# A change to a kernel

A Trainium2 kernel in raw Bass. Each change is traced through the code before it is run; then its result is given, and at the end why.

## The inputs

From the reference program:

~~~python
kernel_name = 'mk_gnn_ffn_d2_gnn_r8_2711c7'
~~~

The reference program's inputs, by name, type and shape:

~~~text
x: float32 [12500, 256]
src: int32 [212500]
dst: int32 [212500]
L0_gnn_W: float32 [256, 256]
L0_gnn_att_src: float32 [4, 64]
L0_gnn_att_dst: float32 [4, 64]
L0_gnn_bias: float32 [256]
L0_ffn_Wr: float32 [256, 8]
L0_ffn_br: float32 [8]
L0_ffn_W1: float32 [8, 256, 256]
L0_ffn_b1: float32 [8, 256]
L0_ffn_g1: float32 [8, 256]
L0_ffn_be1: float32 [8, 256]
L0_ffn_m1: float32 [8, 256]
L0_ffn_v1: float32 [8, 256]
L0_ffn_W2: float32 [8, 256, 256]
L0_ffn_b2: float32 [8, 256]
L0_ffn_g2: float32 [8, 256]
L0_ffn_be2: float32 [8, 256]
L0_ffn_m2: float32 [8, 256]
L0_ffn_v2: float32 [8, 256]
L0_ffn_Wo: float32 [8, 256, 256]
L0_ffn_bo: float32 [8, 256]
L1_gnn_W: float32 [256, 256]
L1_gnn_att_src: float32 [8, 32]
L1_gnn_att_dst: float32 [8, 32]
L1_gnn_bias: float32 [256]
L1_gnn_gamma: float32 [256]
L1_gnn_beta: float32 [256]
L1_ffn_W_gat: float32 [256, 16]
L1_ffn_att_src: float32 [4, 4]
L1_ffn_att_dst: float32 [4, 4]
L1_ffn_b_gat: float32 [16]
L1_ffn_ln_gamma: float32 [16]
L1_ffn_ln_beta: float32 [16]
L1_ffn_W1: float32 [4, 256, 512]
L1_ffn_b1: float32 [4, 512]
L1_ffn_W2: float32 [4, 512, 256]
L1_ffn_b2: float32 [4, 256]
L1_ffn_edge_index: int32 [2, 131072]
~~~

## The kernel

This version passes the check below. Parts that the changes do not touch are left out, as marked.

~~~python
from contextlib import ExitStack
import concourse.bass as bass
from concourse import mybir
ALU = mybir.AluOpType
ACT = mybir.ActivationFunctionType
AX = mybir.AxisListType
F32 = mybir.dt.float32
I32 = mybir.dt.int32
P = 128
NODES, DIM = 12500, 256
NB = -(-NODES // P)
CHUNK = 4
# ... lines 13 to 17 left out
NODE_BITS = 14
NODE_MASK = (1 << NODE_BITS) - 1
KEY = 1 << 29
END = (1 << 30) - (1 << 15)
# ... lines 22 to 26 left out
HALF = 8
BODY = 2 * HALF
LOT = 4
SPAN = 32
class Ctx:
    def __init__(self, nc, stage):
        self.nc, self.stage, self.stack, self.sems = nc, stage, ExitStack(), []
    def __enter__(self):
        self.stack.__enter__()
        return self
    def __exit__(self, *e):
        if e[0] is None and self.sems:
            self.nc.all_engine_barrier()
            self.nc.clear_and_free_semaphores(self.sems)
            self.nc.all_engine_barrier()
        return self.stack.__exit__(*e)
    def sb(self, name, shape, dt=F32):
        return self.stack.enter_context(self.nc.sbuf_tensor(f"{self.stage}_{name}", list(shape), dt))
    def ps(self, name, shape, dt=F32):
        return self.stack.enter_context(self.nc.psum_tensor(f"{self.stage}_{name}", list(shape), dt))
    def sem(self, name):
        self.sems.append(self.nc.alloc_semaphore(f"{self.stage}_{name}"))
        return self.sems[-1]
def loop(eng, start, stop):
    return eng.bass.Fori(start, stop, engines=(eng.engine,), hint_back_edge=True)
class Link:
    def __init__(self, eng, sem, base=0):
        self.eng, self.sem, self.base, self.n = eng, sem, base, 0
    def on(self, eng):
        self.eng = eng
        return self
    def __call__(self, ins):
        self.n += 1
        ins.then_inc(self.sem, 1)
        self.eng.wait_ge(self.sem, self.base + self.n)
def make_constants(nc, c):
    K = {
        "ident": c.sb("ident", [P, P]), "ones": c.sb("ones", [P, P]),
        "iota": c.sb("iota", [P, P]), "iotai": c.sb("iotai", [P, P], I32),
        "low": c.sb("low", [P, 1]), "eps": c.sb("eps", [P, 1]), "bneps": c.sb("bneps", [P, 1]),
    }
    filled, shaped = c.sem("filled"), c.sem("shaped")
    with nc.Block() as block:
        @block.gpsimd
        def _(pool):
            nc.gpsimd.memset(K["ident"][:, :], 0.0).then_inc(filled, 1)
            nc.gpsimd.memset(K["ones"][:, :], 1.0).then_inc(filled, 1)
            nc.gpsimd.memset(K["low"][:, :], LOW)
            nc.gpsimd.memset(K["eps"][:, :], LN_EPS)
            nc.gpsimd.memset(K["bneps"][:, :], BN_EPS)
            nc.gpsimd.iota(K["iotai"][:, :], [[1, P]], base=0, channel_multiplier=0).then_inc(shaped, 1)
            pool.wait_ge(filled, 2)
            nc.gpsimd.affine_select(out=K["ident"][:, :], in_=K["ident"][:, :], compare_op=ALU.not_equal, fill=1.0,
                                    base=0, pattern=[[-1, P]], channel_multiplier=1).then_inc(shaped, 1)
        @block.vector
        def _(dve):
            dve.wait_ge(shaped, 2)
            nc.vector.tensor_copy(K["iota"][:, :], K["iotai"][:, :])
    return K
def sort_keys(nc, K, name, src, dst, keys, tag, own, tables):
    M = keys[0].shape[1]
    LB, PB = M.bit_length() - 1, P.bit_length() - 1
    E = src.shape[0]
    full = E // P
    rest = E - full * P
    edges = full + (rest > 0)
    owned = NB if own else 0
    assert M == 1 << LB and edges + owned <= M and M % 512 == 0 and PB == 7
    shift = NODE_BITS + (1 if own else 0)
    live = lambda block: -(-(edges + owned) // block) * block
    Q = M // 512
    local = LB * (LB + 1) // 2
    ahead = lambda j: local + sum(i + LB for i in range(1, j))
    with Ctx(nc, name) as c:
        srci, dsti = c.sb("srci", [P, edges], I32), c.sb("dsti", [P, edges], I32)
        node, head = c.sb("node", [P, NB], I32), c.sb("head", [P, NB], I32)
        rowno, sign = c.sb("rowno", [P, 1], I32), c.sb("sign", [P, 1])
        across = [c.ps(f"across{q}", [P, 4, P]) for q in range(Q)]
        tables.place(c)
        assert tables.SLOTS == PB and tables.LOT == 8
# ... lines 107 to 112 stand in the diff
                return v[:, :, 0:1, :], v[:, :, 1:2, :]
            v = t.rearrange("c h (x i l) -> c (h x) i l", i=4, l=1 << (j - 1))
            return v[:, :, 0:4:3, :], v[:, :, 1:3, :]
        columns = lambda t, q: t[:, 512 * q:512 * q + 512].rearrange("c (h p) -> c h p", p=P)
        with nc.Block() as block:
            @block.sync
            def _(sp):
                for ap, t in ((src, srci), (dst, dsti)):
                    sp.dma_start(t[:, 0:full], ap[0:full * P].rearrange("(p c) -> p c", p=P)).then_inc(loaded, 16)
                    if rest:
                        sp.dma_start(t[0:rest, full:full + 1],
                                     ap[full * P:E].rearrange("(p c) -> p c", c=1)).then_inc(loaded, 16)
                tables.load(sp)
            @block.gpsimd
# ... lines 127 to 132 stand in the diff
                tt, ts = nc.vector.tensor_tensor, nc.vector.tensor_scalar
                link = Link(dve, made)
                now, n = 0, 0
                def exchange(view):
                    nonlocal now, n
                    if n:
                        dve.wait_ge(stepped, 2 * n)
                    low, high = view(keys[now])
                    to_low, to_high = view(keys[1 - now])
                    tt(to_low, low, high, ALU.min).then_inc(stepped, 1)
                    tt(to_high, low, high, ALU.max).then_inc(stepped, 1)
                    now, n = 1 - now, n + 1
                def mirrored(width, block):
                    def view(t):
                        v = t[:, 0:width].rearrange("p (b s) -> p b s", s=block)
                        return v[:, :, 0:block // 2], v[:, :, block // 2:block][:, :, ::-1]
                    return view
                def apart(width, step):
                    def view(t):
# ... lines 152 to 160 stand in the diff
                if own:
                    link(ts(head[:, :], node[:, :], shift, KEY, ALU.logical_shift_left, ALU.bitwise_or))
                    link(tt(bits(keys[0])[:, edges:edges + NB], head[:, :], node[:, :], ALU.bitwise_or))
                dve.wait_ge(loaded, 64 if rest else 32)
                for a, b, r in ((0, full, P), (full, edges, rest)):
# ... lines 166 to 173 stand in the diff
                    for k in range(l - 2, -1, -1):
                        exchange(apart(width, 1 << k))
                    if l == LB - 2:
                        tables.count(dve, 0, 0)
                        tables.count(dve, 0, 1)
                tables.scale(dve, 0)
                own_moves = 0
                for j in range(1, PB + 1):
                    if j < PB:
                        tables.count(dve, j, 0)
                    for q in range(Q):
                        dve.wait_ge(turned, (j - 1) * 2 * Q + q + 1)
                        (keep, turn), (o_keep, o_turn) = flips(j, across[q][:, :, :]), flips(
                            j, columns(keys[1 - now], q))
                        nc.vector.tensor_copy(o_keep, keep).then_inc(moved, 1)
                        ts(o_turn, turn, -1.0, None, ALU.mult).then_inc(moved, 1)
                        own_moves += 2
                    now = 1 - now
                    dve.wait_ge(moved, own_moves)
                    for k in range(j - 1, -1, -1):
                        exchange(apart(M, 1 << k))
                    if j < PB:
                        tables.count(dve, j, 1)
                    for q in range(Q):
                        dve.wait_ge(turned, (j - 1) * 2 * Q + Q + q + 1)
                        nc.vector.tensor_copy(columns(keys[1 - now], q), across[q][:, :, :]).then_inc(moved, 1)
                        own_moves += 1
                    now = 1 - now
                    dve.wait_ge(moved, own_moves)
                    for k in range(LB - 1, -1, -1):
                        exchange(apart(M, 1 << k))
                        if k == LB // 2 and j < PB:
                            tables.scale(dve, j)
                dve.wait_ge(stepped, 2 * n)
                assert now == settled(M) and n == ahead(PB + 1)
            @block.scalar
            def _(act):
                tables.even(act)
            @block.tensor
            def _(pe):
                for j in range(1, PB + 1):
                    for there, at in ((0, place_of(LB, j)), (j, (place_of(LB, j) + 1 + j) % 2)):
                        pe.wait_ge(stepped, 2 * (ahead(j) + there))
                        for q in range(Q):
                            for h in range(4):
                                mm = nc.tensor.transpose(across[q][:, h, :],
                                                         keys[at][:, (4 * q + h) * P:(4 * q + h + 1) * P],
                                                         K["ident"][:, :])
                            mm.then_inc(turned, 1)
                    tables.multiply(pe, j - 1)
def place_of(LB, j):
    return (LB * (LB + 1) // 2 + sum(i + LB + 2 for i in range(1, j))) % 2
def settled(M):
    return place_of(M.bit_length() - 1, P.bit_length())
class FirstTables:
    SLOTS, LOT, STORES = 7, 8, 4
    def __init__(self, nc, K, name, xin, ws, table, ready):
        self.nc, self.K, self.name, self.ws, self.ready = nc, K, name, ws, ready
        self.xv, self.tv = (t.rearrange("(b p) d -> p b d", p=P) for t in (xin, table))
        self.N = table.shape[0] // P // 2
        self.pairs = [range(s * self.LOT, min(s * self.LOT + self.LOT, self.N)) for s in range(self.SLOTS)]
        assert self.pairs[-1].stop == self.N and len(self.pairs[-1]) > 0
        self.done = [p.stop for p in self.pairs]
    def place(self, c):
        L, C = self.LOT, self.ws.shape[2]
        self.x = [c.sb(f"x{s}", [P, 2, DIM]) for s in range(2 * L)]
        self.xn = [c.sb(f"xn{s}", [P, 2, DIM]) for s in range(L)]
        self.xT = [c.sb(f"xT{h}", [P, KC, 2, P]) for h in range(2)]
        self.rows = [c.sb(f"rows{s}", [P, 2, C]) for s in range(self.STORES)]
        self.stats = c.sb("stats", [P, 2 * L, 6])
        self.mv, self.sd, self.rstd, self.off = ([c.sb(f"{n}{h}", [P, 2 * L, w]) for h in range(2)]
                                                 for n, w in (("mv", 2), ("sd", 1), ("rstd", 1), ("off", 1)))
        self.xTp = [c.ps(f"xTp{h}", [P, KC, 2, P]) for h in range(2)]
        self.hp = [c.ps(f"hp{j}", [P, 512]) for j in range(2)]
        self.x_in = [c.sem(f"x_in{s}") for s in range(2 * L)]
        self.stored = [c.sem(f"stored{s}") for s in range(self.STORES)]
        (self.counted, self.var_ready, self.sd_ready, self.inverted, self.scaled, self.xn_ready, self.xT_ready,
         self.xT_copied, self.h_ready, self.h_copied) = (c.sem(n) for n in (
             "counted", "var_ready", "sd_ready", "inverted", "scaled", "xn_ready", "xT_ready", "xT_copied", "h_ready",
             "h_copied"))
# ... lines 254 to 361 left out
class RouterOrder:
    SLOTS, LOCAL, SEP, PIECES = 6, 4, 32, 7
    def __init__(self, nc, K, c, name, src, dst, sorted_keys, seps, firsts, start, count):
# ... lines 365 to 367 left out
        E = src.shape[0]
        M = self.M = E // P
        self.LB, self.PB = M.bit_length() - 1, P.bit_length() - 1
        assert E == P * M and M == 1 << self.LB and M == 2 * CHUNK * P and self.PB == 7
        SEP = self.SEP
        assert M == SEP * SEP and NB % self.PIECES == 0 and NB % 2 == 0
        self.chunks = self.LOCAL + 2 * self.PB
        words = c.sb(f"{name}words", [P, 4 * M])
        self.srci, self.dsti = (words[:, q * M:(q + 1) * M].bitcast(I32) for q in range(2))
        self.keys = [words[:, q * M:(q + 1) * M] for q in (3, 2)]
        self.rowno, self.sign = c.sb(f"{name}rowno", [P, 1], I32), c.sb(f"{name}sign", [P, 1])
# ... lines 379 to 386 left out
        (self.loaded, self.numbered, self.made, self.stepped, self.turn_ready, self.turned, self.moved, self.emptied,
         self.settled, self.kept, self.firsts_in, self.row_ready, self.seps_in, self.word_ready, self.words_in,
         self.ended, self.start_in) = (c.sem(name + n) for n in (
             "loaded", "numbered", "made", "stepped", "turn_ready", "turned", "moved", "emptied", "settled", "kept",
# ... lines 391 to 394 left out
    def keep(self, sp):
        sp.wait_ge(self.settled, 1)
        sp.dma_start(self.sorted_keys[0:1].rearrange("(p c) -> p c", p=1), self.lead[:, :]).then_inc(self.kept, 16)
        sp.dma_start(self.sorted_keys[1:1 + P * self.M].rearrange("(p c) -> p c", p=P),
                     self.keys[0][:, :].bitcast(I32)).then_inc(self.kept, 16)
        sp.dma_start(self.seps, self.sepc[:, :]).then_inc(self.kept, 16)
        with self.nc.allow_non_contiguous_dma("one word of each partition"):
            sp.dma_start(self.firsts.rearrange("(p c) -> p c", p=P), self.keys[0][:, 0:1]).then_inc(self.kept, 16)
# ... lines 403 to 408 left out
    def number(self):
        nc = self.nc
        nc.gpsimd.iota(self.rowno[:, :], [[0, 1]], base=0, channel_multiplier=1).then_inc(self.numbered, 1)
        nc.gpsimd.iota(self.target[:, :], [[P, NB]], base=1, channel_multiplier=1).then_inc(self.numbered, 1)
# ... lines 413 to 427 left out
    def turn(self, pe, banks, count):
        pe.wait_ge(self.turn_ready, count)
        for q, bank in enumerate(banks):
            for h in range(4):
                mm = self.nc.tensor.transpose(bank[:, h, :], self.keys[0][:, (4 * q + h) * P:(4 * q + h + 1) * P],
                                              self.K["ident"][:, :])
            mm.then_inc(self.turned, 1)
    def vector(self, dve, banks):
        nc, K, keys, M = self.nc, self.K, self.keys, self.M
        tt, ts = nc.vector.tensor_tensor, nc.vector.tensor_scalar
        link = Link(dve, self.made)
        stepped, moved, turned = self.stepped, self.moved, self.turned
        bits = lambda t: t[:, :].bitcast(I32)
# ... lines 441 to 461 left out
        nc.vector.memset(self.lead[:, :], END).then_inc(self.made, 1)
        nc.vector.memset(self.start[0:1, 0:1], 0.0).then_inc(self.made, 1)
        link.n = 2
        dve.wait_ge(self.made, 2)
        dve.wait_ge(self.numbered, 2)
        link(ts(self.target[:, :], self.target[:, :], NODE_BITS, KEY, ALU.logical_shift_left, ALU.bitwise_or))
        link(ts(self.rowno[:, :], self.rowno[:, :], 1, None, ALU.bitwise_and))
        link(nc.vector.tensor_copy(self.sign[:, :], self.rowno[:, :]))
        link(ts(self.sign[:, :], self.sign[:, :], -2.0, 1.0, ALU.mult, ALU.add))
        dve.wait_ge(self.loaded, 32)
        link(ts(self.dsti[:, :], self.dsti[:, :], NODE_BITS, KEY, ALU.logical_shift_left, ALU.bitwise_or))
        link(tt(bits(keys[1]), self.dsti[:, :], self.srci[:, :], ALU.bitwise_or))
        link(ts(keys[1][:, :], keys[1][:, :], self.sign[:, 0:1], None, ALU.mult))
        yield
        spent = 1
        for l in range(1, self.LB + 1):
            for k in range(l - 1, -1, -1):
                if k == l - 1:
                    exchange(*mirrored(keys[now], 1 << l), *mirrored(keys[1 - now], 1 << l))
                else:
                    exchange(*apart(keys[now], 1 << k), *apart(keys[1 - now], 1 << k))
# ... lines 483 to 485 left out
        assert now == 0
# ... lines 487 to 491 left out
        assert spent == self.SLOTS * self.LOCAL
        for j in range(1, self.PB + 1):
            now = j % 2
            for q, bank in enumerate(banks):
                dve.wait_ge(turned, turns + q + 1)
                (keep, turn), (o_keep, o_turn) = flips(j, bank[:, :, :]), flips(j, columns(keys[now], q))
# ... lines 498 to 501 left out
            for slot in range(1, 5):
                for k in range(j - max(2 * slot - 3, 0) - 1, max(j - 2 * slot, -1), -1):
                    exchange(*apart(keys[now], 1 << k), *apart(keys[1 - now], 1 << k))
                if slot == 4:
                    assert now == 0
# ... lines 507 to 509 left out
            for q, bank in enumerate(banks):
                dve.wait_ge(turned, turns + q + 1)
                nc.vector.tensor_copy(columns(keys[now], q), bank[:, :, :]).then_inc(moved, 1)
# ... lines 513 to 516 left out
            for k in range(self.LB - 1, -1, -1):
                exchange(*apart(keys[now], 1 << k), *apart(keys[1 - now], 1 << k))
                if k % 2 == 0 and k:
                    yield
            assert now == 0
# ... lines 522 to 524 left out
            else:
                link(nc.vector.tensor_copy(self.sepc[:, :], keys[0][:, ::self.SEP]))
# ... lines 527 to 536 left out
        assert self.PIECES < 2 * self.SLOTS
# ... lines 538 to 577 left out
class EdgeSums:
    G, LAG = 42, 1
    def __init__(self, nc, K, c, cols, H, F, table, sorted_keys, start, count, nodes, made, fill, rsum, endi, has):
# ... lines 581 to 587 left out
        assert self.REST > 0 and self.NG % 2 == 0
# ... lines 589 to 593 left out
        self.ad = c.sb("read", [P, most, H])
# ... lines 595 to 597 left out
        self.head0, self.base = c.sb("rehead0", [P, 1], I32), c.sb("rebase", [P, 1], I32)
# ... lines 599 to 601 left out
        (self.loaded, self.numbered, self.moved, self.ready, self.began_in, self.ad_in, self.piece, self.diff_ready,
         self.exp_ready, self.piece_done, self.kept) = (c.sem("re" + n) for n in (
             "loaded", "numbered", "moved", "ready", "began_in", "ad_in", "piece", "diff_ready", "exp_ready",
# ... lines 605 to 609 left out
        assert cols - -(-2 * (cols + 1) // X) >= 2 * self.G
# ... lines 611 to 619 left out
    def split_keys(self, dve):
        nc, cols, has, first, tmpn = self.nc, self.cols, self.has, self.first, self.tmpn
        dst, dstf, inner, before = self.dst, self.dstf, self.lone, self.run
        link = Link(dve, self.ready)
        ts, tt, copy = nc.vector.tensor_scalar, nc.vector.tensor_tensor, nc.vector.tensor_copy
# ... lines 625 to 627 left out
        link(ts(self.src[:, :], dst[:, 1:cols + 1], NODE_MASK, None, ALU.bitwise_and))
        link(ts(dst[:, :], dst[:, :], NODE_BITS, NODE_MASK, ALU.arith_shift_right, ALU.bitwise_and))
# ... lines 630 to 636 left out
        dve.wait_ge(self.numbered, 1)
        link(copy(self.goal[:, :], self.base[:, :]))
# ... lines 639 to 645 left out
        link(nc.vector.scalar_tensor_tensor(out=tmpn[:, :], in0=self.start[:, :], scalar=-1.0,
                                            in1=self.count[:, :], op0=ALU.add, op1=ALU.add))
        link(ts(tmpn[:, :], tmpn[:, :], 0.0, None, ALU.max))
        link(copy(self.endi[:, :], tmpn[:, :]))
        assert link.n == self.SPLIT
    def span(self, g):
        return (g * self.G, self.G if g < self.NG else self.REST)
    def fetch(self, pool):
        nc, G = self.nc, self.G
        nc.gpsimd.iota(self.base[:, :], [[0, 1]], base=0, channel_multiplier=self.cols).then_inc(self.numbered, 1)
# ... lines 656 to 679 left out
    def highs(self, dve, g, col, n, landed):
        nc, H, W, X = self.nc, self.H, self.W, self.X
        tt, ts, scan = nc.vector.tensor_tensor, nc.vector.tensor_scalar, nc.vector.tensor_tensor_scan
        link = Link(dve, self.piece, g * (self.HIGHS + self.SUMS))
# ... lines 684 to 696 left out
        link(nc.vector.scalar_tensor_tensor(out=score, in0=score, scalar=SLOPE, in1=score, op0=ALU.mult, op1=ALU.max))
# ... lines 698 to 707 left out
        assert link.n == self.HIGHS
    def sums(self, dve, g, col, n):
        nc, H, W, D = self.nc, self.H, self.W, self.D
        link = Link(dve, self.piece, g * (self.HIGHS + self.SUMS) + self.HIGHS)
# ... lines 712 to 724 left out
        assert link.n == self.SUMS
# ... lines 726 to 814 left out
def edge_layout(nc, K, name, keys, cols, sorted_keys, lay):
    M = keys.shape[1]
# ... lines 817 to 819 left out
    with Ctx(nc, name) as c:
        lead = c.sb("lead", [1, 1], I32)
        spread, below = c.sb("spread", [P, P]), c.sb("below", [P, M])
# ... lines 823 to 825 left out
        rows = c.sb("rows", [P, M])
# ... lines 827 to 842 left out
        (numbered, spread_ready, spread_turned, kept, row_ready, row_in, pos_ready, win_in, masks_ready, ready, turned,
         taken, stored, ch) = (c.sem(n) for n in (
             "numbered", "spread_ready", "spread_turned", "kept", "row_ready", "row_in", "pos_ready", "win_in",
# ... lines 846 to 851 left out
        with nc.Block() as block:
            @block.sync
            def _(sp):
                sp.dma_start(sorted_keys[1:1 + P * M].rearrange("(p c) -> p c", p=P), keys[:, :].bitcast(I32))\
# ... lines 856 to 869 left out
            def _(pool):
                nc.gpsimd.iota(blockno[:, :], [[0, 1]], base=0, channel_multiplier=1).then_inc(numbered, 1)
                nc.gpsimd.iota(tilei[:, :], [[1, KB]], base=0, channel_multiplier=KB).then_inc(numbered, 1)
# ... lines 873 to 882 left out
            def _(dve):
                link = Link(dve, ch)
                tt, ts, stt = nc.vector.tensor_tensor, nc.vector.tensor_scalar, nc.vector.scalar_tensor_tensor
                link(nc.vector.memset(lead[:, :], END))
                link(nc.vector.tensor_copy(spread[:, :], keys[:, 0:1].to_broadcast([P, P])))
                dve.sem_inc(spread_ready, 1)
                dve.wait_ge(numbered, 2)
# ... lines 890 to 895 left out
                link(ts(at[:, :], row[:, :], float(M), None, ALU.mult))
# ... lines 897 to 931 left out
                link(ts(dsti[:, :, :], win[:, :, :], NODE_BITS + 1, NODE_MASK, ALU.arith_shift_right, ALU.bitwise_and))
                link(nc.vector.tensor_copy(dstf[:, :, :], dsti[:, :, :]))
                link(ts(win[:, :, :], win[:, :, :], NODE_MASK, None, ALU.bitwise_and))
# ... lines 935 to 961 left out
def sum_messages(nc, K, name, tiles, H, table, lay, acc, arena, beside):
    W, R, D, G, T = DIM + H, DIM + 2 * H, DIM // H, H // 4, SPAN
    N = tiles // T
    LOTS, LEAD, BANKS, RING = T // LOT, 4, 4, 4
    HEAD = T // 2
    STEPS = 19
    WC, AC = slice(DIM, DIM + H), slice(DIM, DIM + 2 * H)
    assert tiles % T == 0 and N % 2 == 0 and H % 4 == 0 and T % BANKS == 0 and LOTS % RING == 0
    with Ctx(nc, name) as c:
# ... lines 971 to 977 left out
        to = [c.sb(f"to{q}", [P, LOT, P]) for q in range(RING)]
# ... lines 979 to 996 left out
        with nc.Block() as block:
# ... lines 998 to 1048 left out
            def _(act):
                def rows_to(a, k, q, turn):
# ... lines 1051 to 1053 left out
                    for u in range(LOT):
                        ab = nc.scalar.activation(to[s][:, u, :], K["iota"][:, :], ACT.Abs,
# ... lines 1056 to 1094 left out
            def _(pe):
# ... lines 1096 to 1123 left out
                def early(a, k):
                    for u in range(HEAD):
# ... lines 1126 to 1128 left out
                def both(b, a, k):
                    turn_in(k)
                    for u in range(HEAD, T):
                        if u == HEAD + 15:
# ... lines 1133 to 1142 left out
                for u in range(HEAD, T):
                    add_up(1, N - 1, u)
            @block.vector
            def _(dve):
# ... lines 1147 to 1234 left out
                            op0=ALU.add, op1=ALU.add).then_inc(weighed, 1)
                    elif s == 12:
                        done(14)
                        stt(out=wide(score[:, :, :, :]), in0=wide(score[:, :, :, :]), scalar=SLOPE,
                            in1=wide(score[:, :, :, :]), op0=ALU.mult, op1=ALU.max).then_inc(weighed, 1)
                        stt(out=fixc[:, :], in0=fixc[:, :], scalar=SLOPE, in1=fixc[:, :], op0=ALU.mult, op1=ALU.max)\
                            .then_inc(weighed, 1)
                    elif s == 13:
                        done(16)
                        tt(low[:, :, :], score[:, 0, :, :], score[:, 1, :, :], ALU.subtract).then_inc(weighed, 1)
                        tt(fixc[:, :], fixc[:, :], score[:, 1, :, 0], ALU.subtract).then_inc(weighed, 1)
                    elif s == 14:
                        done(18)
                        ts(fixc[:, :], fixc[:, :], FLOOR, None, ALU.max).then_inc(weighed, 1)
                    elif s == 17:
                        dve.wait_ge(fix_exp, k + 1)
                        ts(fix[0:1, :], fix[0:1, :], -1.0, None, ALU.add).then_inc(fix_ready, 1)
                def blocks(a, u, n):
                    _, b = nc.values_load_multi_w_load_instructions(
                        blk[a][0:1, u:u + n], engines=[mybir.EngineType.DVE], min_val=0, max_val=NB - 1)
                    return b
                def message(a, k, u):
                    if u == 0:
                        dve.wait_ge(exp_ready, k + 1)
                    m = slot[a][:, u, 0:DIM].rearrange("p (h d) -> p h d", h=H)
                    tt(m, m, slot[a][:, u, WC].unsqueeze(2).to_broadcast([P, H, D]), ALU.mult).then_inc(msg_ready, 1)
                def add(k, u, b):
                    row = acc[:, bass.ds(b, 1), :].rearrange("p a c -> p (a c)")
                    dve.wait_ge(added, k * T + u + BANKS)
                    if u == 0:
                        dve.wait_ge(fixed, k + 1)
                        part = row[:, 0:DIM].rearrange("p (h d) -> p h d", h=H)
                        stt(out=part, in0=fixp[:, 0:H].unsqueeze(2).to_broadcast([P, H, D]), scalar=1.0, in1=part,
                            op0=ALU.add, op1=ALU.mult)
                        stt(out=row[:, WC], in0=fixp[:, 0:H], scalar=1.0, in1=row[:, WC],
                            op0=ALU.add, op1=ALU.mult).then_inc(corrected, 1)
                        dve.wait_ge(corrected, k + 1)
                    dve.wait_ge(summed, k * T + u + 1 + RING * LOT)
                    tt(row, row, sump[u % BANKS][:, 0:W], ALU.add).then_inc(added, 1)
                def early(a, k):
                    for u in range(HEAD):
                        message(a, k, u)
                        if u == 1:
                            weigh(17, a, k, None)
                        if u == LEAD:
                            b = blocks(a, 0, 2 * LOT)
                        elif u == LEAD + 2 * LOT:
                            b = blocks(a, 2 * LOT, LOT)
                        if u >= LEAD:
                            add(k, u - LEAD, b[(u - LEAD) % (2 * LOT)])
                def both(o, a, k, turn):
                    b = blocks(o, HEAD - LEAD, 2 * LOT)
                    for s in range(HEAD):
                        weigh(s, a, k, turn)
                        message(o, k - 1, HEAD + s)
                        if s == 2 * LOT:
                            b = blocks(o, HEAD - LEAD + 2 * LOT, 2 * LOT)
                        add(k - 1, HEAD - LEAD + s, b[s % (2 * LOT)])
                    b = blocks(o, T - LEAD, LOT)
                    for u in range(LEAD):
                        message(a, k, u)
                        if u == 1:
                            weigh(17, a, k, None)
                        add(k - 1, T - LEAD + u, b[u])
                    b = blocks(a, 0, 2 * LOT)
                    for u in range(LEAD, HEAD):
                        message(a, k, u)
                        if u == LEAD + 2 * LOT:
                            b = blocks(a, 2 * LOT, LOT)
                        add(k, u - LEAD, b[(u - LEAD) % (2 * LOT)])
                nc.vector.memset(acc[:, :, :], 0.0).then_inc(added, BANKS)
                nc.vector.memset(passb[:, :, T:T + 1], LOW).then_inc(cleared, 1)
                nc.vector.memset(over[:, 0, :, T:T + 1], LOW).then_inc(cleared, 1)
                nc.vector.memset(over[:, 1, :, T:T + 1], 0.0).then_inc(cleared, 1)
                dve.wait_ge(cleared, 3)
                for s in range(HEAD):
                    weigh(s, 0, 0, 0)
                early(0, 0)
                with loop(dve, 0, N // 2 - 1) as i:
                    both(0, 1, i * 2 + 1, i)
# ... lines 1315 to 1324 stand in the diff
    copied = c.sem("x_copied")
    zero = arena[:, 0:extra * DIM // 100]
    take = extra * DIM // 100
    blank = fill.rearrange("(p c) w -> p (c w)", p=P)
    part = blank.shape[1] // 8
    assert part <= take
    with Ctx(nc, "begin") as s:
        loaded, cleared, ch = s.sem("loaded"), s.sem("cleared"), s.sem("ch")
        work = []
        for w, att_src, att_dst, ws, at in layers:
            F = w.shape[1]
            att, prod = arena[:, take:take + 2 * F], arena[:, take + 2 * F:take + (2 + KC) * F]
            work.append((w, att_src, att_dst, ws, at, F, att.rearrange("p (q f) -> p q f", q=2),
                         prod.rearrange("p (k f) -> p k f", k=KC)))
            take += (2 + KC) * F
        with nc.Block() as block:
            @block.sync
            def _(sp):
                for w, att_src, att_dst, ws, at, F, att, prod in work:
                    sp.dma_start(ws[:, :, at:at + F], w.rearrange("(k p) f -> p k f", p=P)).then_inc(loaded, 16)
                    for q, a in enumerate((att_src, att_dst)):
                        sp.dma_start(att[:, q, :], a.rearrange("h d -> (h d)").partition_broadcast(P))\
                          .then_inc(loaded, 16)
                sp.dma_start(xp[0:NODES, :].rearrange("(a b) d -> a (b d)", a=100),
                             x.rearrange("(a b) d -> a (b d)", a=100)).then_inc(copied, 16)
                sp.wait_ge(cleared, 1)
                sp.dma_start(xp[NODES:ROWS, :].rearrange("(a b) d -> a (b d)", a=100), zero[0:100, :])\
                  .then_inc(copied, 16)
                for q in range(8):
                    sp.dma_start(blank[:, q * part:(q + 1) * part], zero[:, 0:part]).then_inc(copied, 16)
            @block.vector
            def _(dve):
                link = Link(dve, ch)
                nc.vector.memset(zero, 0.0).then_inc(cleared, 1)
                dve.wait_ge(loaded, 16 * 3 * len(work))
                for w, att_src, att_dst, ws, at, F, att, prod in work:
                    H = att_src.shape[0]
                    for q, o in ((0, 0 if at else F), (1, at + F if at else F + H)):
                        link(nc.vector.tensor_tensor(prod, ws[:, :, at:at + F],
                                                     att[:, q, :].unsqueeze(1).to_broadcast([P, KC, F]), ALU.mult))
                        link(nc.vector.tensor_reduce(ws[:, :, o:o + H], prod.rearrange("p k (h d) -> p k h d", h=H),
                                                     AX.X, ALU.add))
    return copied, 160
def node_tables(nc, K, name, xin, ws, table, keep):
    N, XS, HS = NB // 2, 4, 4
    assert NB % 2 == 0
    C, TW = ws.shape[2], table.shape[1]
    with Ctx(nc, name) as c:
        x = [c.sb(f"x{s}", [P, 2, DIM]) for s in range(XS)]
        xn = [c.sb(f"xn{h}", [P, 2, DIM]) for h in range(2)]
        xT = [c.sb(f"xT{h}", [P, KC, 2, P]) for h in range(2)]
        rows = [c.sb(f"rows{s}", [P, 2, C]) for s in range(HS)] if keep is None else []
        stats = [c.sb(f"stats{h}", [P, 2, 6]) for h in range(2)]
        mv = [c.sb(f"mv{h}", [P, 2, 2]) for h in range(2)]
        sd = [c.sb(f"sd{h}", [P, 2, 1]) for h in range(2)]
        rstd = [c.sb(f"rstd{h}", [P, 2, 1]) for h in range(2)]
        xTp = [c.ps(f"xTp{h}", [P, KC, 2, P]) for h in range(2)]
        hp = [[c.ps(f"hp{h}{j}", [P, 512]) for j in range(2)] for h in range(2)]
        (var_ready, sd_ready, scaled, xn_ready, xT_ready, xT_copied, h_ready, h_copied, counted) = (
            c.sem(n) for n in ("var_ready", "sd_ready", "scaled", "xn_ready", "xT_ready", "xT_copied", "h_ready",
                               "h_copied", "counted"))
        x_in = [c.sem(f"x_in{s}") for s in range(XS)]
        stored = [c.sem(f"stored{s}") for s in range(HS)]
        xv = xin.rearrange("(b p) d -> p b d", p=P)
        tv = table.rearrange("(b p) d -> p b d", p=P)
        made = lambda n: rows[n % HS][:, :, :] if keep is None else keep[:, 2 * n:2 * n + 2, :]
        with nc.Block() as block:
            @block.sync
            def _(sp):
                for n in range(N):
                    if n >= XS:
                        sp.wait_ge(xn_ready, n - XS + 1)
                    sp.dma_start(x[n % XS][:, :, :], xv[:, 2 * n:2 * n + 2, :]).then_inc(x_in[n % XS], 16)
            @block.vector
            def _(dve):
                def spread(n):
                    h = n % 2
                    if n >= 2:
                        dve.wait_ge(xn_ready, n - 1)
                    dve.wait_ge(x_in[n % XS], 16 * (n // XS + 1))
# ... lines 1405 to 1485 left out
def finish_and_route(nc, K, name, acc, H, xin, xout, bias, gamma, ws, table, keep, arena, beside, start, count, fill):
    D = DIM // H
    N, R = NB // 2, 4
    C, TW = ws.shape[2], table.shape[1]
    assert NB % 2 == 0 and TW == C
    with Ctx(nc, name) as c:
# ... lines 1492 to 1517 left out
        blocks = lambda d: d.rearrange("(b p) d -> p b d", p=P)
        xv, ov, tv = blocks(xin), blocks(xout), blocks(table)
# ... lines 1520 to 1721 left out
def mix_experts(nc, K, name, acc, H, bias, xin, xout, beta, lifted, w, order, spare):
# ... lines 1723 to 1729 left out
    with Ctx(nc, name) as c:
# ... lines 1731 to 1755 left out
        with nc.Block() as block:
# ... lines 1757 to 1774 left out
            def _(pool):
# ... lines 1776 to 1795 left out
                assert order.chunks + 6 == NCH - 1
# ... lines 1797 to 1911 left out
            def _(dve):
# ... lines 1913 to 1923 left out
                base = link.n
                part = lambda i, J: acc[:, bass.ds(i * CHUNK, J), 0:DIM]
                def normal(i, J=CHUNK):
# ... lines 1927 to 1939 left out
                    assert link.n == XLINKS
                def step(i, J, later, looped=False):
                    link = Link(dve, ch, i * LINKS + base)
# ... lines 1943 to 1980 left out
                    assert link.n == LINKS
                assert NE == order.SLOTS + 2
# ... lines 1983 to 1993 left out
                assert next(ordering, True)
# ... lines 1995 to 2015 left out
def expert_outputs(nc, K, name, xin, z, w, edges, room):
# ... lines 2017 to 2025 left out
    with Ctx(nc, name) as c:
# ... lines 2027 to 2040 left out
        with nc.Block() as block:
# ... lines 2042 to 2145 left out
            def _(dve):
# ... lines 2147 to 2150 left out
                def normal(i, J=CHUNK):
# ... lines 2152 to 2156 left out
                    assert link.n == LINKS
# ... lines 2158 to 2175 left out
                assert NE == 4
# ... lines 2177 to 2185 left out
def choose_and_sum(nc, K, name, rsum, endi, has, H, NE, asn, adn, hn, bias, gamma, beta, xin, z, out):
    F, X = H * NE, 2 * H + H * NE
    PARTS = ((0, 16), (16, 44), (44, NB))
    N, XS, YS = NB // 2, 8, 4
    REST = NODES - (NB - 1) * P
    assert NB % 2 == 0 and REST > 0 and all(a % 2 == 0 for a, _ in PARTS)
# ... lines 2192 to 2325 left out
                def add(n):
                    s = n % XS
                    dve.wait_ge(x_in[s], 32 * (n // XS + 1))
                    if n >= YS:
                        dve.wait_ge(stored[n % YS], 16 * (n // YS))
                    if n:
                        dve.wait_ge(done, n)
                    for e in range(NE):
                        for j in range(2):
                            before = x[s] if e == 0 else ysum
                            o = y[n % YS] if e == NE - 1 else ysum
                            m = stt(out=o[:, j, :], in0=zs[s][:, j, e * DIM:(e + 1) * DIM],
                                    scalar=gate[:, 2 * n + j, e:e + 1], in1=before[:, j, :], op0=ALU.mult, op1=ALU.add)
                        if e < NE - 1:
                            m.then_inc(summed, 1)
                            dve.wait_ge(summed, n * (NE - 1) + e + 1)
                    m.then_inc(done, 1)
# ... lines 2343 to 2347 left out
def gnn_two_layers(nc, a, out):
    def dram(name, shape, dt=F32):
        return nc.dram_tensor(name, shape, dt).ap()
    with Ctx(nc, "k") as c:
# ... lines 2352 to 2376 left out
        assert RE == P * rcols
        rsorted = dram("rsorted", (1 + RE,), I32)
        rstart, rcount = c.sb("rstart", [P, NB]), c.sb("rcount", [P, NB])
        E = a["src"].shape[0]
# ... lines 2381 to 2385 left out
        assert P * cols + 2 <= P * slots + P
# ... lines 2387 to 2390 left out
        with Ctx(nc, "so") as s:
            keys = [s.sb(f"keys{j}", [P, slots]) for j in range(2)]
            sort_keys(nc, K, "sk", a["src"], a["dst"], keys, KEY | 1 << NODE_BITS, True,
                      FirstTables(nc, K, "g0nt", xs[0], wide[0], htab[0], ready))
            edge_layout(nc, K, "el", keys[settled(slots)], cols, sorted_keys, lay)
# ... lines 2396 to 2448 left out
~~~

## The check

Each version is built for the chip and then run in the instruction-level simulator with its race detector on. The run must end, and the outputs must be finite and agree with the reference within bounds. A version can fail by a data race, a semaphore race, a deadlock, NaN or inf, wrong values, a read of memory that it has not written, or a refusal by the build. The simulator fills memory that was never written with NaN and refuses most reads of bytes that still belong to an earlier tile.

## Change 1, to the kernel above

~~~diff
--- before.py
+++ after.py
@@ -107,6 +107,8 @@
         loaded, numbered, made, stepped, turned, moved = (
             c.sem(n) for n in ("loaded", "numbered", "made", "stepped", "turned", "moved"))
         bits = lambda t: t[:, :].bitcast(I32)
+        apiece = (NB * P - (M - full)) // P
+        assert apiece > 0 and NB * P <= NODE_MASK
         def flips(j, t):
             if j == PB:
                 v = t.rearrange("c h (i l) -> c h i l", i=2)
@@ -127,6 +129,9 @@
             def _(pool):
                 nc.gpsimd.iota(rowno[:, :], [[0, 1]], base=0, channel_multiplier=1).then_inc(numbered, 1)
                 nc.gpsimd.iota(node[:, :], [[1, NB]], base=0, channel_multiplier=NB).then_inc(numbered, 1)
+                for t in keys:
+                    nc.gpsimd.iota(bits(t)[:, full:M], [[1, M - full]], base=END, channel_multiplier=apiece)\
+                      .then_inc(numbered, 1)
                 tables.store(pool)
             @block.vector
             def _(dve):
@@ -152,9 +157,7 @@
                         v = t[:, 0:width].rearrange("p (b i s) -> p b i s", i=2, s=step)
                         return v[:, :, 0, :], v[:, :, 1, :]
                     return view
-                for t in keys:
-                    link(nc.vector.memset(bits(t), END))
-                dve.wait_ge(numbered, 2)
+                dve.wait_ge(numbered, 4)
                 link(ts(rowno[:, :], rowno[:, :], 1, None, ALU.bitwise_and))
                 link(nc.vector.tensor_copy(sign[:, :], rowno[:, :]))
                 link(ts(sign[:, :], sign[:, :], -2.0, 1.0, ALU.mult, ALU.add))
@@ -166,8 +169,8 @@
                     if a < b:
                         link(ts(dsti[0:r, a:b], dsti[0:r, a:b], shift, tag, ALU.logical_shift_left, ALU.bitwise_or))
                         link(tt(bits(keys[0])[0:r, a:b], dsti[0:r, a:b], srci[0:r, a:b], ALU.bitwise_or))
-                for t in keys:
-                    link(ts(t[:, :], t[:, :], sign[:, 0:1], None, ALU.mult))
+                for t, a in ((keys[0], 0), (keys[1], full)):
+                    link(ts(t[:, a:M], t[:, a:M], sign[:, 0:1], None, ALU.mult))
                 for l in range(1, LB + 1):
                     width = min(M, live(max(256, 1 << l)))
                     exchange(mirrored(width, 1 << l))
@@ -1315,10 +1318,12 @@
                     both(1, 0, i * 2 + 2, i + 1)
                 both(0, 1, N - 1, N // 2 - 1)
                 for u in range(HEAD, T):
+                    if (u - HEAD) % LOT == 0:
+                        b = blocks(1, u - LEAD, LOT)
                     message(1, N - 1, u)
-                for u in range(HEAD - LEAD, T):
-                    if (u - HEAD + LEAD) % LOT == 0:
-                        b = blocks(1, u, LOT)
+                    add(N - 1, u - LEAD, b[u % LOT])
+                b = blocks(1, T - LEAD, LOT)
+                for u in range(T - LEAD, T):
                     add(N - 1, u, b[u % LOT])
 def begin(nc, c, x, xp, arena, fill, layers):
     extra = ROWS - NODES
~~~

### Trace

1. The hunks in order.
   (a) `apiece` and an assert: host arithmetic on M, `full`, NB.
   (b) The Pool program gains two `iota` writes to `bits(t)[:, full:M]` of both key buffers, each raising `numbered` by 1.
   (c) Vector loses two linked memsets of both buffers to END, and its wait becomes `wait_ge(numbered, 4)`.
   (d) The sign multiply covers all of `keys[0]` but only columns `full:M` of `keys[1]`.
   (e) The `sum_messages` tail: messages 16..31 of k = N-1 are interleaved with adds 12..27, then adds 28..31; touches `slot`, `acc`, `sump`, `msg_ready`, `summed`, `added` and register lists `b`.

2. Host arithmetic. NB = ceil(12500/128) = 98, so NB*P = 12544, and `NB * P <= NODE_MASK` is 12544 <= 16383. With w = M - full, apiece = (12544 - w)//128, positive for any plausible w. E = 100000 serves as an illustration: full = 781, rest = 32, edges = 782, edges + owned = 880, M = 1024, w = 243, apiece = 96. The largest offset is 127*96 + 242 = 12434. In general, 127*(12544-w)/128 + w - 1 stays below 12544. The assert holds.

3. Do the new pads stay above every real key, and finite as floats? END = 2^30 - 2^15, so pads lie in [END, END + 12543], below 2^30, whose bits are 2.0. No NaN pattern arises. The largest own or edge key has dst at most 12543: 2^29 + 12543*32768 + 32767 is about 948 million, below END = 1073709056. A pad shifted right by 15 still gives 32767, masked to 16383: low offsets never reach bit 14. The dst field is therefore what it was. If the iota rounded internally to fp32, offsets would move by multiples of 64 and remain under 2^14, leaving the dst field alone; the Trainium skill does not say how iota computes. The operand is int32 SBUF on GpSimd, where iota belongs.

4. Who reads the low bits? `ts(win, win, NODE_MASK, ...)` makes them source indices, so pads now gather rows below 12544 instead of row 0. Could such a row be missing? `node` is iota with channel multiplier 98 over 98 columns, values 0..12543, and the own keys carry `node` in their low bits. Rows up to 12543 are thus already gathered as sources. Pads' dst 16383 lies outside any node block, as before. The lines that turn dst into masks are left out, but their input is unchanged.

5. Is every byte of `keys[0]` written? Columns 0:full come from the first edge pair on 128 rows; column full, rows 0:rest, from the second pair; columns edges:edges+98 from the own pair; all the rest of full:M from the iota, including rows rest..127 of column full. The iota must land before the own and edge writes. Vector executes `dve.wait_ge(numbered, 4)` before any key write; the semaphore has exactly four Pool increments (rowno, node, two keys), so value 4 means all four completed. Those edges order Pool's writes before Vector's. No other printed wait uses this `numbered`.

6. `keys[1][:, 0:full]` now has no initial writer. Who reads it first? `exchange` reads `keys[now]` with now = 0 and writes `keys[1]`. For l = 1, width = min(M, live(256)), at least edges + owned, hence at least full; `mirrored` writes both halves of every block, so columns 0:width of `keys[1]` are filled before the second exchange reads them. The next exchange waits `stepped >= 2*n`. The scaling line touches only `full:M`, which the iota wrote. No unwritten read.

7. Columns beyond width: can the two buffers disagree, or does the sort break? Both iotas have the same base and multiplier and both tails are multiplied by the same sign, so they match. But pads are no longer equal: in odd rows, multiplied by -1, an untouched tail descends, while a merge wants ascending halves. Take edges + owned = 1661, M = 2048: width is 1792 for l <= 8, then live(512) = 2048 at l = 9. The right half of the last block, columns 1792:2048, has not been sorted. The question is whether real keys land wrongly. A min/max network moves keys consistently with any threshold. For a threshold at any real key, all tail pads are on one side, a constant run, which is sorted. So every real key reaches its place; only pads may be permuted among themselves, all with dst 16383. In the 880 illustration live(256) = 1024 = M and no tail exists. The suspicion closes on order among pads alone.

8. Does the removed memset pair take a wait with it? `link` counts its own increments, and each call waits on `base + n`; `made` is met by Vector only in the printed code. `rowno` is read after the numbered wait, as before. The first exchange comes after both linked multiplies, each waited for.

9. Could Pool's early key write meet an older user? `keys` come from stage "so", a new allocation made after the constant arena. `Ctx.__exit__` puts an all-engine barrier after earlier stages that own semaphores. The zero-fill DMAs still in flight from `begin` read `arena`; the `arena` allocation line is left out, but `begin` receives it as an argument, so it outlives that stage.

10. Tail of `sum_messages`: HEAD = 16, LEAD = 4, LOT = 4, T = 32. The last `both(0, 1, N - 1, ...)` ends with `add(k, u - LEAD, ...)` for u up to 15, so adds reach 11 of k = N-1 and messages reach 15. New trips: u = 16 loads `blocks(1, 12, 4)`, message 16, add 12 with b[0]; u = 17, add 13 with b[1]; u = 20 loads 16..19; u = 24 add 20 with b[0] of blocks 20..23; u = 31 add 27 with b[3] of 24..27. Then `blocks(1, 28, 4)` and adds 28..31 with b[0..3]. Each of 12..31 occurs once, with its own block number. Five loads of four registers, the same number as the old range(12, 32).

11. Could interleaving deadlock? add(12) waits `summed >= 32k + 12 + 1 + 16` and `added >= 32k + 12 + 4`. The first needs TensorE to sum tile 12, whose message was issued in `both`; the second counts the four memset increments plus all earlier adds. For u = 31, add 27 needs message 27, issued four trips back. `both` itself runs `message(o, k - 1, HEAD + s)` followed by `add(k - 1, HEAD - LEAD + s, ...)`: the same distance of four. Nothing in an add depends on a message later than that already issued. TensorE's tail `add_up(1, N - 1, u)` runs u in order; its body is left out, but a sump bank is now released earlier than in the old order, never later.

12. Bank conflict in the tail? add reads `sump[u % BANKS]` only after `summed` for that tile; TensorE's refill of that bank is four tiles later and its wait lines are unseen, but Vector's increments on `added` keep the same per-tile values. Also `tt(row, row, ...)` on repeated blocks waits for all earlier adds through `added`, so a read after write in `acc` is ordered by semaphore.

13. Weighing. The riskiest new access is the second exchange's read of `keys[1]` below column `full`, closed by the first exchange writing all of 0:width with width >= edges + owned. Pad permutation in odd rows is real in some sizes but touches no real key. The tail follows the steady-state distance. The residue is unseen mask code and the iota's treatment of a large base. The forecast is a pass.

Verdict before the run: it passes the check (chance of passing: 87 in 100).

### Result

The version passed the check. It also gave the right result on a Trainium2 chip.

## Why change 1 passed

A near version read memory that it had not written, or went out of bounds:

~~~text
RuntimeError: Attempt to read data for sbuf tensor so_keys1 (id: 24) accessed memory that's partially uninitialized
~~~

From that version to this one:

~~~diff
--- before.py
+++ after.py
@@ -170,6 +170,6 @@
                         link(ts(dsti[0:r, a:b], dsti[0:r, a:b], shift, tag, ALU.logical_shift_left, ALU.bitwise_or))
                         link(tt(bits(keys[0])[0:r, a:b], dsti[0:r, a:b], srci[0:r, a:b], ALU.bitwise_or))
-                for t in keys:
-                    link(ts(t[:, :], t[:, :], sign[:, 0:1], None, ALU.mult))
+                for t, a in ((keys[0], 0), (keys[1], full)):
+                    link(ts(t[:, a:M], t[:, a:M], sign[:, 0:1], None, ALU.mult))
                 for l in range(1, LB + 1):
                     width = min(M, live(max(256, 1 << l)))
~~~

The easiest break was `keys[1]`. The change drops `link(nc.vector.memset(bits(t), END))`, which had written every column of both buffers. The new iota writes only `bits(t)[:, full:M]`. In `keys[0]` the first edge pair's write supplies the other columns, 0:full, but nothing fills columns 0:full of `keys[1]` before the sort.

The kept line is `for t, a in ((keys[0], 0), (keys[1], full))`: the sign multiply reads `keys[1]` only where the iota has written it, after `dve.wait_ge(numbered, 4)`, the count of all four Pool increments. Columns 0:full are then written by the first `exchange`, from `keys[0]`. With l = 1 its width is at least `edges + owned`, and `mirrored` covers both halves of each block. The next exchange reads `keys[1]` only after its wait on `stepped`.

The near version differs only in multiplying `t[:, :]` for both buffers, so it read the unwritten part of `keys[1]`. Its message names `so_keys1` as "partially uninitialized", which fits that line alone. In the kernel before the change the full memset protected the same multiply. The rule, that a read must not touch unwritten bytes, comes from the stated check and the message.

The trace in hindsight. The forecast was right. Step 6 decided it: `keys[1][:, 0:full]` has no initial writer, and the first exchange fills it before any read. Steps 5 and 8 supply the wait on `numbered` and the safe removal of the memsets.

Step 3 has one false phrase, "offsets would move by multiples of 64". Between 2^29 and 2^30 fp32 values lie 64 apart, so rounding moves an offset by at most 32; its conclusion about the dst field stands.

Steps 4, 11 and 12 leaned on left-out lines for the masks and TensorE's waits. The correct results in the simulator and on the chip answer those doubts for this input; they do not show whether iota is exact.

To carry over. When a full-buffer memset is replaced by a partial fill, list for each buffer the columns that still get a writer, and check that every in-place operation before the first full write reads only those columns.
